# A change to a kernel

A Trainium2 kernel in raw Bass. Each change is traced through the code before it is run; then its result is given, and at the end why.

## The inputs

From the reference program:

~~~python
kernel_name = 'mk_conv_seq_d2_conv_nchw128_r2_b4e403'
~~~

The reference program's inputs, by name, type and shape:

~~~text
x: float32 [16, 64, 64, 64]
L0_conv_w1: float32 [64, 64, 3, 3]
L0_conv_b1: float32 [64]
L0_conv_w2: float32 [64, 64, 3, 3]
L0_conv_b2: float32 [64]
L1_conv_qkv_w: float32 [192, 64]
L1_conv_o1_w: float32 [64, 64]
L1_conv_o2_w: float32 [64, 64]
L1_conv_kln_w: float32 [8, 1, 8]
L1_conv_kln_b: float32 [8, 1, 8]
L1_conv_vln_w: float32 [8, 1, 8]
L1_conv_vln_b: float32 [8, 1, 8]
~~~

## The kernel

This version passes the check below. Parts that the changes do not touch are left out, as marked.

~~~python
import concourse.bass as bass
from concourse import mybir
from contextlib import ExitStack
F32 = mybir.dt.float32
F32R = mybir.dt.float32r
ALU = mybir.AluOpType
ACT = mybir.ActivationFunctionType
AX = mybir.AxisListType
IMAGES, CH, ROWS, COLS = 16, 64, 64, 64
P = 2 * CH
PAIRS = IMAGES // 2
GROUPS = ROWS // 2
SKEWED = GROUPS + 1
PIX = GROUPS * COLS
STEPS = 3
H_STEP = 1.0 / 3.0
K = 3
PADDED = COLS + 2
BANK = 512
HEADS, HD = 8, 8
KV = 2 * CH
LN_EPS = 1e-5
ONE = CH + 1
BLOCKS = PIX // P
PER_BANK = BANK // (2 * KV)
PROJ = BLOCKS // PER_BANK
PX_BANK = 2 * PER_BANK
TAILS = PIX // BANK
SIZES = ((7, 7, 7, 6, 6), (8, 8, 8, 8))
SLOTS = [(k, k % 2, (k // 2) % 2, k // 4) for k in range(4 * STEPS)]
CHUNKS = [(slot, img, conv, step, sum(SIZES[conv][:n]), size)
          for slot, img, conv, step in SLOTS for n, size in enumerate(SIZES[conv])]
NC = len(CHUNKS)
# ... lines 34 to 69 stand in the diff
              53: steps(INVERT, 0, 1) + steps(NORMALISE, 0, 0, 1) + steps(PROJECT, 1, 2, 3)}
LAST = (steps(PROJECT, 1, 4, 5) + steps(NORMALISE, 0, 2, 3) + steps(OUTER, 0, 0, 1, 2, 3) + steps(DEVIATION, 1, 0)
        + steps(PROJECT, 1, 6, 7) + steps(NORMALISE, 0, 4, 5, 6, 7) + steps(OUTER, 0, 4, 5, 6, 7)
        + steps(DEVIATION, 1, 1) + steps(INVERT, 1, 0) + steps(FOLD, 0, 0) + steps(NORMALISE, 1, 0)
        + steps(FOLD, 0, 1) + steps(NORMALISE, 1, 1) + steps(FOLD, 0, 2) + steps(INVERT, 1, 1) + steps(FOLD, 0, 3)
        + steps(NORMALISE, 1, 2) + steps(UP, 0, 0) + steps(NORMALISE, 1, 3, 4) + steps(UP, 0, 1)
        + steps(NORMALISE, 1, 5) + steps(DOWN, 0, 0) + steps(NORMALISE, 1, 6) + steps(UP, 0, 2)
        + steps(NORMALISE, 1, 7) + steps(DOWN, 0, 1) + steps(OUTER, 1, *range(PROJ)) + steps(FOLD, 1, 0)
# ... lines 78 to 87 stand in the diff
    return isinstance(i, int) and i == value
def conv_attention_kernel(nc, x, w1, b1, w2, b2, qkv_w, o1_w, o2_w, kln_w, kln_b, vln_w, vln_b, out):
    x_v = x.rearrange("(i k) c (j p) w -> i k p c j w", k=2, p=2)
    out_v = out.rearrange("(i k) c (j p) w -> i k p c j w", k=2, p=2)
    ctx = ExitStack()
    with ctx:
        def sb(name, shape, dt=F32):
            return ctx.enter_context(nc.sbuf_tensor(name, shape, dt))
        def sem(name):
            return ctx.enter_context(nc.semaphore(name))
        def pair_of(name, shape, dt=F32):
# ... lines 99 to 124 stand in the diff
        gw_lo = pair_of("gw_lo", [P, P], F32R)
        o2_hi = sb("o2_hi", [P, P], F32R)
        o2_lo = sb("o2_lo", [P, P], F32R)
        b1_col = sb("b1_col", [P, 1])
        b2_col = sb("b2_col", [P, 1])
        b2_third = sb("b2_third", [P, 1])
# ... lines 131 to 134 left out
        v_affine = sb("v_affine", [ONE, CH])
        ln_cols = sb("ln_cols", [CH, 2])
        q_w = sb("q_w", [ONE, CH])
        o1_t = sb("o1_t", [CH, CH])
        outer_sb = sb("outer_sb", [ONE, ONE])
# ... lines 140 to 155 stand in the diff
        small_ps = banks[7]
        outer_ps = small_ps[0:ONE, 0:ONE]
        half_ps = small_ps[0:ONE, 128:128 + CH]
        head_ps = small_ps[0:CH, 192:192 + CH]
        mix_ps = small_ps[0:CH, 256:256 + CH]
        gw_ps = small_ps[:, 320:320 + CH]
        w_in = [sem(f"w_in{k}") for k in range(2)]
        biases_in = sem("biases_in")
        rest_in = sem("rest_in")
        zeroed = sem("zeroed")
        ident_made = sem("ident_made")
        consts_made = sem("consts_made")
        taps_ready = sem("taps_ready")
        transposed = sem("transposed")
        w_hi_written = sem("w_hi_written")
        setup_step = sem("setup_step")
        weights_split = sem("weights_split")
# ... lines 173 to 180 stand in the diff
        x_hi_split = sem("x_hi_split")
        x_split = sem("x_split")
        proj_ready = sem("proj_ready")
        proj_taken = sem("proj_taken")
        squares_summed = sem("squares_summed")
        std_ready = sem("std_ready")
        std_eps = sem("std_eps")
        rstd_ready = sem("rstd_ready")
        normalised = sem("normalised")
        small_ready = sem("small_ready")
        gw_hi_written = sem("gw_hi_written")
        small_taken = sem("small_taken")
        up_ready = sem("up_ready")
        gelu_done = sem("gelu_done")
        g_split = sem("g_split")
# ... lines 196 to 202 stand in the diff
        REST_DMAS = 3 + 3 + 4
        TAPS_AT, TRANSPOSE_AT, SPLIT_AT = {0: 1, 5: 2}, {1: 1, 6: 2}, {2: 1, 8: 2}
        @block.sync
        def _(sp):
            def load_half(i, k, half):
                groups = slice(16 * half, 16 * half + 16)
# ... lines 209 to 213 left out
            for p in range(2):
                sp.dma_start(b1_col[CH * p:CH * p + CH, :], b1.rearrange("(c a) -> c a", a=1)).then_inc(biases_in, 16)
                sp.dma_start(b2_col[CH * p:CH * p + CH, :], b2.rearrange("(c a) -> c a", a=1)).then_inc(biases_in, 16)
            for half in range(2):
                load_half(0, 1, half)
            sp.dma_start(w_raw[1], w2.rearrange("o c y x -> o (c y x)")).then_inc(w_in[1], 16)
            qkv_v = qkv_w.rearrange("(h t d) c -> t h d c", h=HEADS, t=3)
            for t, rows in enumerate((q_w[0:CH, :], kv_rows[0:CH, :], kv_rows[CH:P, :])):
                sp.dma_start(rows, qkv_v[t]).then_inc(rest_in, 16)
            sp.dma_start(o1_rows, o1_w).then_inc(rest_in, 16)
            for r in range(2):
                sp.dma_start(o_rows[:, r, :], o2_w).then_inc(rest_in, 16)
# ... lines 226 to 232 stand in the diff
                for half in range(2):
                    load_half(i + 1, k, half)
            def store(a, k, c):
# ... lines 236 to 243 stand in the diff
                    load(i, 1)
                if stores:
                    for k in range(2):
                        for c in range(TAILS):
                            store(i - 1, k, c)
            iteration(0, True, False)
            with sp.Fori(1, PAIRS - 1) as i:
# ... lines 251 to 267 stand in the diff
            nc.gpsimd.affine_select(out=head_mask[:, :, :], in_=head_mask[:, :, :], compare_op=ALU.is_ge, fill=0.0,
                                    base=0, pattern=[[-HD, HEADS], [0, HD]], channel_multiplier=1).then_inc(zeroed, 1)
            pool.wait_ge(zeroed, 3)
            nc.gpsimd.affine_select(out=head_mask[:, :, :], in_=head_mask[:, :, :], compare_op=ALU.is_ge, fill=0.0,
                                    base=HD - 1, pattern=[[HD, HEADS], [0, HD]], channel_multiplier=-1
                                    ).then_inc(consts_made, 1)
        @block.scalar
        def _(act):
            act.dma_start(w_raw[0], w1.rearrange("o c y x -> o (c y x)")).then_inc(w_in[0], 16)
            def split_x_hi(i, k, half):
                groups = slice(16 * half, 16 * half + 16)
# ... lines 279 to 281 left out
            def split_w_hi(k):
                act.wait_ge(transposed, k + 1)
                for xx in range(K):
                    at = k * 2 * K + xx
                    nc.scalar.activation(w_hi[:, at:at + K + 1:K, :], w_ps(xx), ACT.Copy).then_inc(w_hi_written, 1)
# ... lines 287 to 290 left out
            def set_up(n):
                if n == 0:
                    for half in range(2):
                        split_x_hi(0, 1, half)
                if SPLIT_AT.get(n) == 1:
# ... lines 296 to 312 stand in the diff
                    rows = kv_last if img and uses is RING_LAST else kv
                    if kind == PROJECT:
                        done = a * 2 * PROJ + img * PROJ + k
                        act.wait_ge(proj_ready, done + 1)
                        if img and k == 0 and uses is RING_USES:
                            act.wait_ge(small_ready, a * 10 + 1)
                        ps = ring_ps[uses.index(s) % RING]
                        nc.scalar.activation(rows[:, 2 * PX_BANK * k:2 * PX_BANK * (k + 1), 0:CH],
                                             ps[:, :].rearrange("p (g c) -> p g c", c=CH), ACT.Copy)
                        if img or k >= 2:
                            act.wait_ge(squares_summed, done - 1)
                        nc.scalar.activation(squares[k % 2][:, :], ps[:, :], ACT.Square).then_inc(proj_taken, 1)
                    elif kind == DEVIATION:
                        act.wait_ge(squares_summed, a * 2 * PROJ + img * PROJ + (k + 1) * PROJ // 2)
                        half = slice(k * PROJ // 2, (k + 1) * PROJ // 2)
                        nc.scalar.activation(rstd[img][:, half, :], variance[:, half, :], ACT.Sqrt,
                                             scale=1.0 / (HD - 1)).then_inc(std_ready, 1)
                    elif kind == UP:
                        done = a * 2 * TAILS + img * TAILS + k
                        act.wait_ge(up_ready, done + 1)
                        if img or k >= 2:
                            act.wait_ge(g_split, done - 1)
                            act.wait_ge(down_ready, done - 1)
                        ps = ring_ps[uses.index(s) % RING]
                        nc.scalar.activation(g[k % 2][:, :], ps[:, :], ACT.Gelu)
# ... lines 338 to 344 stand in the diff
                    if first:
# ... lines 346 to 353 stand in the diff
            with act.Fori(1, PAIRS - 1) as i:
                iteration(i, attends=True, splits=True)
            iteration(PAIRS - 1, attends=True, splits=False)
            attention(PAIRS - 1, LAST, RING_LAST)
        @block.vector
        def _(dve):
            v = nc.vector
            steps = 0
            def link(instruction):
                nonlocal steps
                steps += 1
                instruction.then_inc(setup_step, 1)
                dve.wait_ge(setup_step, steps)
            def taps(k):
# ... lines 368 to 371 left out
                for r in range(K):
                    last = v.tensor_copy(w_taps[k][:, :, 1 + r, :], raw[:, r if k == 0 else K - 1 - r, :, :])
                return last
            def split_w_lo(k):
                for xx in range(K):
                    at = k * 2 * K + xx
                    dve.wait_ge(w_hi_written, k * K + xx + 1)
# ... lines 379 to 384 stand in the diff
                v.tensor_tensor(x_lo[k][:, groups, 1:COLS + 1], x_in[k][:, groups, :],
                                x_hi[k][:, groups, 1:COLS + 1].bitcast(F32), ALU.subtract).then_inc(x_split, 1)
            def split_small(hi, lo, value):
                link(v.tensor_copy(hi, value))
                return v.tensor_tensor(lo, value, hi.bitcast(F32), ALU.subtract)
            def set_up(n):
                if n == 0:
                    for half in range(2):
                        split_x_lo(0, 1, half)
                if TAPS_AT.get(n) == 1:
                    dve.wait_ge(biases_in, 16 * 4)
# ... lines 396 to 401 stand in the diff
                        v.memset(w[:, :].bitcast(F32), 0.0)
                    v.memset(kv_head[CH:ONE, :], 0.0)
                    v.memset(q_w[CH:ONE, :], 0.0)
                    dve.wait_ge(rest_in, 16 * REST_DMAS)
# ... lines 406 to 411 left out
                if SPLIT_AT.get(n) == 2:
# ... lines 413 to 419 left out
                    for p in range(2):
                        rows = slice(CH * p, CH * p + CH)
# ... lines 422 to 425 left out
                    v.tensor_copy(o1_t[:, :], banks[7][0:CH, KV + CH:KV + 2 * CH]).then_inc(weights_split, 1)
            dve.wait_ge(ident_made, 1)
            taps(0).then_inc(taps_ready, 1)
            for k in range(2):
                for t in (x_hi, x_lo):
                    v.memset(t[k][:, :, 0:PADDED:PADDED - 1].bitcast(F32), 0.0)
# ... lines 432 to 473 stand in the diff
                    rows = kv_last if img and uses is RING_LAST else kv
                    bank = a * 2 * PROJ + img * PROJ + k
                    tail = a * 2 * TAILS + img * TAILS + k
                    if kind == PROJECT:
                        dve.wait_ge(proj_taken, bank + 1)
                        v.tensor_reduce(variance[:, k, :], squares[k % 2][:, :].rearrange("p (h d) -> p h d", d=HD),
                                        AX.X, ALU.add).then_inc(squares_summed, 1)
                    elif kind == INVERT:
                        half = rstd[img][:, k * PROJ // 2:(k + 1) * PROJ // 2, :]
                        dve.wait_ge(std_ready, a * 4 + img * 2 + k + 1)
                        v.tensor_scalar(half, half, LN_EPS, None, ALU.add).then_inc(std_eps, 1)
                        dve.wait_ge(std_eps, a * 4 + img * 2 + k + 1)
                        v.reciprocal(half, half).then_inc(rstd_ready, 1)
                    elif kind == NORMALISE:
                        dve.wait_ge(rstd_ready, a * 4 + img * 2 + k // (PROJ // 2) + 1)
                        rows = rows[:, 2 * PX_BANK * k:2 * PX_BANK * (k + 1), 0:CH].rearrange("p g (h d) -> p g h d", d=HD)
                        scale = rstd[img][:, k, :].rearrange("p (g h a) -> p g h a", h=HEADS, a=1)
# ... lines 491 to 495 left out
                    elif kind == FOLD:
# ... lines 497 to 499 left out
                        elif k == 1:
                            v.tensor_tensor(kv_head[0:CH, :], head_ps, head_mask[:, :, :].rearrange("p h d -> p (h d)"),
                                            ALU.mult).then_inc(small_taken, 1)
                        elif k == 2:
                            v.tensor_tensor(mix[:, 0, :], mix_ps, ident2[:, 0, :], ALU.add)
                            v.tensor_tensor(mix[:, 1, :], mix_ps, ident2[:, 1, :], ALU.add).then_inc(small_taken, 1)
                        else:
                            for p in range(2):
                                rows = cols = slice(CH * p, CH * p + CH)
                                v.tensor_copy(gw_hi[img][rows, cols], gw_ps[rows, :]).then_inc(gw_hi_written, 1)
# ... lines 510 to 513 left out
                    elif kind == UP:
                        dve.wait_ge(gelu_done, tail + 1)
                        v.tensor_tensor(g_lo[k % 2][:, :], g[k % 2][:, :], g_hi[k % 2][:, :].bitcast(F32),
# ... lines 517 to 525 stand in the diff
                    if not splits and n == SLOT_END[3]:
                        v.memset(kv_last[:, :, CH:ONE], 1.0)
                    if first:
# ... lines 529 to 536 stand in the diff
            with dve.Fori(1, PAIRS - 1) as i:
                iteration(i, attends=True, splits=True)
            iteration(PAIRS - 1, attends=True, splits=False)
            attention(PAIRS - 1, LAST, RING_LAST)
        @block.tensor
        def _(pe):
            mm = nc.tensor.matmul
            def transpose_taps(k):
                pe.wait_ge(taps_ready, k + 1)
                for xx in range(K):
                    for q in range(4):
                        last = nc.tensor.transpose(w_ps(xx)[:, q // 2, CH * (q % 2):CH * (q % 2 + 1)],
                                                   w_taps[k][:, xx, q:q + 2, :].rearrange("o s c -> o (s c)"),
                                                   ident[0:CH, 0:CH])
                last.then_inc(transposed, 1)
# ... lines 552 to 562 left out
            transpose_taps(0)
            pe.wait_ge(weights_split, 1)
            def three(ps, lhs, rhs, first, last):
# ... lines 566 to 571 stand in the diff
                    pe.wait_ge(x_split, i * 4 + 2 * slot + 1 + (g0 + size >= GROUPS // 2))
                elif g0 == 0:
# ... lines 574 to 604 stand in the diff
                    kind, img, k = s
# ... lines 606 to 612 stand in the diff
                        for j in range(PER_BANK):
                            at = slice(P * (PER_BANK * k + j), P * (PER_BANK * k + j + 1))
                            to = ps[:, 2 * KV * j:2 * KV * (j + 1)]
                            mm(to, f_hi[img][:, at], kvw_hi[:, :], start=True, stop=False)
                            mm(to, f_hi[img][:, at], kvw_lo[:, :], start=False, stop=False)
                            last = mm(to, f_lo[img][:, at], kvw_hi[:, :], start=False, stop=True)
                        last.then_inc(proj_ready, 1)
                    elif kind == OUTER:
                        pe.wait_ge(normalised, a * 2 * PROJ + img * PROJ + k + 1)
                        if img and k == 0:
                            pe.wait_ge(small_taken, a * 10 + 5)
                        for j in range(PX_BANK):
                            at = 2 * (PX_BANK * k + j)
                            last = mm(outer_ps, rows[:, at, :], rows[:, at + 1, :], start=(k == 0 and j == 0),
                                      stop=(k == PROJ - 1 and j == PX_BANK - 1))
                        if k == PROJ - 1:
                            last.then_inc(small_ready, 1)
                    elif kind == FOLD:
# ... lines 631 to 635 left out
                        elif k == 2:
                            last = mm(mix_ps, kv_head[:, :], q_w[:, :], start=True, stop=True)
                        else:
                            last = mm(gw_ps, mix[:, :, :].rearrange("p r c -> p (r c)"), o1_t[:, :],
                                      start=True, stop=True)
                        last.then_inc(small_ready, 1)
                    elif kind == UP:
                        if k == 0:
                            pe.wait_ge(small_taken, a * 10 + img * 5 + 5)
                        at = slice(BANK * k, BANK * (k + 1))
                        three(ring_free(a, s, uses)[:, :], (gw_hi[img][:, :], gw_lo[img][:, :]), (f_hi[img][:, at], f_lo[img][:, at]),
                              True, True).then_inc(up_ready, 1)
                    elif kind == DOWN:
                        pe.wait_ge(g_split, tail + 1)
                        three(ring_free(a, s, uses)[:, :], (o2_hi[:, :], o2_lo[:, :]), (g_hi[k % 2][:, :], g_lo[k % 2][:, :]),
                              True, True).then_inc(down_ready, 1)
            def iteration(i, attends, splits, first=False):
                for n in range(NC):
                    convolve(i, n)
                    if first:
# ... lines 656 to 663 stand in the diff
            iteration(PAIRS - 1, attends=True, splits=False)
            attention(PAIRS - 1, LAST, RING_LAST)
_INS = ["x", "L0_conv_w1", "L0_conv_b1", "L0_conv_w2", "L0_conv_b2", "L1_conv_qkv_w", "L1_conv_o1_w", "L1_conv_o2_w",
# ... lines 667 to 681 left out
~~~

## The check

Each version is built for the chip and then run in the instruction-level simulator with its race detector on. The run must end, and the outputs must be finite and agree with the reference within bounds. A version can fail by a data race, a semaphore race, a deadlock, NaN or inf, wrong values, a read of memory that it has not written, or a refusal by the build. The simulator fills memory that was never written with NaN and refuses most reads of bytes that still belong to an earlier tile.

## Change 1, to the kernel above

~~~diff
--- before.py
+++ after.py
@@ -34,36 +34,37 @@
 SLOT_END = [sum(c[0] <= slot for c in CHUNKS) for slot in range(len(SLOTS))]
 CONV_BANKS = 3
 RING = 4
-assert NC % CONV_BANKS == 0
+QUARTERS = 4
+HALF = COLS // 2
+def winograd(n):
+    return CHUNKS[n][1] == 1 and CHUNKS[n][2] == 1
+HI_COPIES = sum(c[1] == 1 or c[2] == 1 for c in CHUNKS)
+UNITS = [1 + winograd(n) for n in range(NC)]
+UNIT = [sum(UNITS[:n]) for n in range(NC)]
+NU = sum(UNITS)
+assert NU % CONV_BANKS == 0
+DRAINS = 4
+def last_use(n):
+    mine = {(UNIT[n] + k) % DRAINS for k in range(UNITS[n])}
+    before = [(m, UNIT[m % NC], UNITS[m % NC]) for m in range(n - NC, n)]
+    return max(m for m, unit, units in before if mine & {(unit + k) % DRAINS for k in range(units)})
 X_SPLIT = {46: (0, 0), 47: (0, 1), 48: (1, 0), 49: (1, 1)}
 PROJECT, DEVIATION, INVERT, NORMALISE, OUTER, FOLD, UP, DOWN = (
     "project", "deviation", "invert", "normalise", "outer", "fold", "up", "down")
 def steps(kind, img, *numbers):
     return [(kind, img, k) for k in numbers]
-EARLY = {50: steps(PROJECT, 0, 0, 1, 2),
-         51: steps(PROJECT, 0, 3, 4, 5) + steps(DEVIATION, 0, 0),
-         52: steps(PROJECT, 0, 6, 7) + steps(DEVIATION, 0, 1) + steps(INVERT, 0, 0),
-         53: steps(INVERT, 0, 1)}
 LATE = {n: [] for n in range(NC)}
-for _k in range(PROJ):
-    LATE[_k // 2] += steps(NORMALISE, 0, _k)
-    LATE[_k // 2 + 1] += steps(OUTER, 0, _k)
-    LATE[_k + 5] += steps(PROJECT, 1, _k)
-for _half in range(2):
-    LATE[9 + 4 * _half] += steps(DEVIATION, 1, _half)
-    LATE[10 + 4 * _half] += steps(INVERT, 1, _half)
-for _k in range(PROJ):
-    _gap = 12 + _k // 2 + _k // 4
-    LATE[_gap] += steps(NORMALISE, 1, _k)
-    LATE[_gap + 1] += steps(OUTER, 1, _k)
-for _k in range(4):
-    LATE[5 + _k] += steps(FOLD, 0, _k)
-    LATE[18 + _k] += steps(FOLD, 1, _k)
-for _img, _at in ((0, 17), (1, 22)):
-    for _c in range(TAILS):
-        LATE[_at + _c] += steps(UP, _img, _c)
-    for _c in range(TAILS):
-        LATE[_at + 1 + _c] += steps(DOWN, _img, _c)
+for _kind, _img, _gaps in (
+        (PROJECT, 0, (0, 0, 1, 1, 2, 2, 3, 3)), (DEVIATION, 0, (3, 4)), (INVERT, 0, (4, 6)),
+        (NORMALISE, 0, (8, 10, 10, 11, 11, 12, 12, 13)), (OUTER, 0, (10, 11, 11, 12, 12, 13, 13, 18)),
+        (FOLD, 0, (19, 20, 21, 22)),
+        (PROJECT, 1, (18, 18, 19, 19, 20, 20, 21, 21)), (DEVIATION, 1, (21, 22)), (INVERT, 1, (22, 24)),
+        (NORMALISE, 1, (26, 28, 28, 29, 29, 30, 30, 31)), (OUTER, 1, (28, 29, 29, 30, 30, 31, 31, 32)),
+        (UP, 0, (31, 36, 37, 38)), (DOWN, 0, (36, 37, 38, 39)),
+        (FOLD, 1, (36, 37, 38, 39)),
+        (UP, 1, (39, 40, 46, 47)), (DOWN, 1, (40, 46, 47, 48))):
+    for _k, _gap in enumerate(_gaps):
+        LATE[_gap] += steps(_kind, _img, _k)
 EARLY_LAST = {50: steps(PROJECT, 0, 0, 1, 2, 3),
               51: steps(PROJECT, 0, 4, 5, 6, 7) + steps(DEVIATION, 0, 0, 1),
               52: steps(INVERT, 0, 0) + steps(PROJECT, 1, 0, 1),
@@ -78,10 +79,10 @@
         + steps(UP, 0, 3) + steps(FOLD, 1, 1) + steps(DOWN, 0, 2) + steps(FOLD, 1, 2) + steps(DOWN, 0, 3)
         + steps(FOLD, 1, 3) + steps(UP, 1, 0, 1) + steps(DOWN, 1, 0) + steps(UP, 1, 2) + steps(DOWN, 1, 1)
         + steps(UP, 1, 3) + steps(DOWN, 1, 2, 3))
-def ring_uses(early, late):
-    return [s for part in (early, late) for s in sum(part.values(), []) if s[0] in (PROJECT, UP, DOWN)]
-RING_USES = ring_uses(EARLY, LATE)
-RING_LAST = ring_uses(EARLY_LAST, {0: LAST})
+def ring_uses(todo):
+    return [s for s in todo if s[0] in (PROJECT, UP, DOWN)]
+RING_USES = ring_uses(sum(LATE.values(), []))
+RING_LAST = ring_uses(sum(EARLY_LAST.values(), []) + LAST)
 assert sorted(RING_USES) == sorted(RING_LAST)
 assert len(RING_USES) % RING == 0
 def i_is(i, value):
@@ -99,26 +100,30 @@
             return [sb(f"{name}{k}", shape, dt) for k in range(2)]
         x_in_both = sb("x_in", [P, BLOCKS * 2 * 2 * ONE])
         x_in = [x_in_both[:, PIX * k:PIX * (k + 1)].rearrange("p (j w) -> p j w", w=COLS) for k in range(2)]
-        x_res = pair_of("x_res", [P, GROUPS, COLS])
+        x_res = pair_of("x_res", [P, PIX])
         x_hi = pair_of("x_hi", [P, GROUPS, PADDED], F32R)
         x_lo = pair_of("x_lo", [P, GROUPS, PADDED], F32R)
-        t_hi = pair_of("t_hi", [P, SKEWED, PADDED], F32R)
-        t_lo = pair_of("t_lo", [P, SKEWED, PADDED], F32R)
-        drain = [sb(f"drain{k}", [P, BANK]) for k in range(CONV_BANKS)]
-        f = pair_of("f", [P, PIX])
+        t_hi = sb("t_hi", [P, SKEWED, PADDED], F32R)
+        t_lo = sb("t_lo", [P, SKEWED, PADDED], F32R)
+        v_hi = sb("v_hi", [P, QUARTERS, SKEWED, HALF], F32R)
+        v_lo = sb("v_lo", [P, QUARTERS, SKEWED, HALF], F32R)
+        drain = [sb(f"drain{k}", [P, 8, PADDED]) for k in range(DRAINS)]
+        combined = sb("combined", [P, QUARTERS * max(SIZES[0]) * HALF])
         f_hi = pair_of("f_hi", [P, PIX], F32R)
         f_lo = pair_of("f_lo", [P, PIX], F32R)
         kv = sb("kv", [P, BLOCKS * 2 * 2, ONE])
         kv_last = x_in_both[:, :].rearrange("p (g c) -> p g c", c=ONE)
-        squares = pair_of("squares", [P, BANK])
         variance = sb("variance", [P, PROJ, BANK // HD])
         rstd = pair_of("rstd", [P, PROJ, BANK // HD])
         g = pair_of("g", [P, BANK])
+        squares = g
         g_hi = pair_of("g_hi", [P, BANK], F32R)
         g_lo = pair_of("g_lo", [P, BANK], F32R)
-        y = [sb(f"y{k}", [P, BANK]) for k in range(4)]
+        y = pair_of("y", [P, BANK])
         w_hi = sb("w_hi", [P, 2 * 2 * K, P], F32R)
         w_lo = sb("w_lo", [P, 2 * 2 * K, P], F32R)
+        u_hi = sb("u_hi", [P, 2, 2, P], F32R)
+        u_lo = sb("u_lo", [P, 2, 2, P], F32R)
         kvw_hi = sb("kvw_hi", [P, 2 * KV], F32R)
         kvw_lo = sb("kvw_lo", [P, 2 * KV], F32R)
         gw_hi = pair_of("gw_hi", [P, P], F32R)
@@ -140,16 +145,16 @@
         half_affine = sb("half_affine", [ONE, CH])
         kv_head = sb("kv_head", [ONE, CH])
         mix = sb("mix", [CH, 2, CH])
-        w_raw = [f[k][0:CH, 0:CH * K * K] for k in range(2)]
-        w_taps = [f[k][0:CH, 1024:1024 + K * (K + 2) * CH].rearrange("o (x s c) -> o x s c", x=K, s=K + 2)
+        w_raw = [x_res[k][0:CH, 0:CH * K * K] for k in range(2)]
+        w_taps = [x_res[k][0:CH, 1024:1024 + K * (K + 2) * CH].rearrange("o (x s c) -> o x s c", x=K, s=K + 2)
                   for k in range(2)]
         kv_rows = squares[0][:, 0:CH]
         kv_rows2 = squares[0][:, 0:2 * CH].rearrange("o (r c) -> o r c", r=2)
         o_rows = squares[1][0:CH, 0:2 * CH].rearrange("o (r c) -> o r c", r=2)
         o1_rows = squares[1][0:CH, 2 * CH:3 * CH]
-        kvw_sum = g[0][:, 0:KV // HD]
-        kvw_mean = g[0][:, 64:64 + KV // HD]
-        kvw_centred = g[1][:, 0:KV]
+        kvw_sum = y[0][:, 0:KV // HD]
+        kvw_mean = y[0][:, 64:64 + KV // HD]
+        kvw_centred = y[1][:, 0:KV]
         banks = [ctx.enter_context(nc.psum_tensor(f"bank{k}", [P, BANK], F32)) for k in range(8)]
         conv_ps = banks[0:CONV_BANKS]
         ring_ps = banks[CONV_BANKS:CONV_BANKS + RING]
@@ -173,8 +178,10 @@
         conv_ready = sem("conv_ready")
         drained = sem("drained")
         edge_cleared = sem("edge_cleared")
+        columns_combined = sem("columns_combined")
+        pairs_combined = sem("pairs_combined")
+        quarters_combined = sem("quarters_combined")
         residual_added = sem("residual_added")
-        final_relu = sem("final_relu")
         hi_written = sem("hi_written")
         conv_out = sem("conv_out")
         x_loaded = [[sem(f"x_loaded{k}_{half}") for half in range(2)] for k in range(2)]
@@ -196,7 +203,8 @@
         down_ready = sem("down_ready")
         down_added = sem("down_added")
         y_ready = sem("y_ready")
-        stored = [sem(f"stored{k}") for k in range(4)]
+        f_hi_added = sem("f_hi_added")
+        stored = [sem(f"stored{k}") for k in range(2)]
         def w_ps(xx):
             return ring_ps[xx][:, 0:2 * P].rearrange("p (s o) -> p s o", s=2)
         block = ctx.enter_context(nc.Block())
@@ -226,7 +234,7 @@
             for k, (w, b, mat) in enumerate(((kln_w, kln_b, k_affine), (vln_w, vln_b, v_affine))):
                 sp.dma_start(ln_cols[:, k:k + 1], w.rearrange("h a d -> (h d) a")).then_inc(rest_in, 16)
                 sp.dma_start(mat[CH:ONE, :], b.rearrange("h a d -> a (h d)")).then_inc(rest_in, 16)
-            for k in range(4):
+            for k in range(2):
                 sp.sem_inc(stored[k], 32)
             def load(i, k):
                 sp.wait_ge(conv_out, i * NC + SLOT_END[2 + k])
@@ -236,8 +244,8 @@
                 sp.wait_ge(y_ready, a * 2 * TAILS + k * TAILS + c + 1)
                 for p in range(2):
                     sp.dma_start(out_v[a, k, p][:, c * 8:c * 8 + 8, :],
-                                 y[c][CH * p:CH * p + CH, :].rearrange("c (j w) -> c j w", w=COLS)
-                                 ).then_inc(stored[c], 16)
+                                 y[c % 2][CH * p:CH * p + CH, :].rearrange("c (j w) -> c j w", w=COLS)
+                                 ).then_inc(stored[c % 2], 16)
             def iteration(i, loads, stores):
                 if loads:
                     load(i, 0)
@@ -251,17 +259,18 @@
                 iteration(i, True, True)
             iteration(PAIRS - 1, False, True)
             iteration(PAIRS, False, True)
-            for k in range(4):
-                sp.wait_ge(stored[k], 32 * (1 + IMAGES))
+            for k in range(2):
+                sp.wait_ge(stored[k], 32 * (1 + IMAGES * TAILS // 2))
         @block.gpsimd
         def _(pool):
             nc.gpsimd.memset(ident[:, :], 0.0).then_inc(zeroed, 1)
             pool.wait_ge(zeroed, 1)
             nc.gpsimd.affine_select(out=ident[:, :], in_=ident[:, :], compare_op=ALU.not_equal, fill=1.0,
                                     base=0, pattern=[[-1, P]], channel_multiplier=1).then_inc(ident_made, 1)
-            for k in range(2):
-                for t in (t_hi, t_lo):
-                    nc.gpsimd.memset(t[k][:, :, 0:PADDED:PADDED - 1].bitcast(F32), 0.0).then_inc(consts_made, 1)
+            for t in (t_hi, t_lo):
+                nc.gpsimd.memset(t[:, :, 0:PADDED:PADDED - 1].bitcast(F32), 0.0).then_inc(consts_made, 1)
+            for k in range(DRAINS):
+                nc.gpsimd.memset(drain[k][:, :, 0:PADDED:PADDED - 1], 0.0).then_inc(consts_made, 1)
             nc.gpsimd.memset(kv[:, :, CH:ONE], 1.0).then_inc(consts_made, 1)
             nc.gpsimd.memset(head_mask[:, :, :], 1.0 / (ROWS * COLS)).then_inc(zeroed, 1)
             pool.wait_ge(zeroed, 2)
@@ -296,17 +305,27 @@
                     split_w_hi(1)
             def drain_conv(i, n):
                 slot, img, conv, step, g0, size = CHUNKS[n]
-                act.wait_ge(conv_ready, i * NC + n + 1)
-                if not (i_is(i, 0) and n < CONV_BANKS):
-                    act.wait_ge(conv_out, i * NC + n - CONV_BANKS + 1)
-                to, at = drain[n % CONV_BANKS][:, 0:size * COLS], conv_ps[n % CONV_BANKS][:, 0:size * COLS]
-                if conv == 0:
-                    nc.scalar.activation(to, at, ACT.Relu, bias=b1_col[:, :])
-                    nc.scalar.activation(t_hi[img][:, g0:g0 + size, 1:COLS + 1],
-                                         at.rearrange("p (j w) -> p j w", w=COLS), ACT.Relu, bias=b1_col[:, :]
-                                         ).then_inc(drained, 1)
-                else:
-                    nc.scalar.activation(to, at, ACT.Identity, bias=b2_third[:, :], scale=H_STEP).then_inc(drained, 1)
+                m = last_use(n)
+                for part in range(UNITS[n]):
+                    unit = UNIT[n] + part
+                    act.wait_ge(conv_ready, i * NU + unit + 1)
+                    if part == 0 and not (i_is(i, 0) and m < 0):
+                        act.wait_ge(conv_out, i * NC + m + 1)
+                    to = drain[unit % DRAINS][:, 0:size, 1:COLS + 1]
+                    bank = conv_ps[unit % CONV_BANKS]
+                    at = bank[:, 0:size * COLS].rearrange("p (j w) -> p j w", w=COLS)
+                    if conv == 0:
+                        if img == 0:
+                            nc.scalar.activation(to, at, ACT.Relu, bias=b1_col[:, :])
+                            to = t_hi[:, g0:g0 + size, 1:COLS + 1]
+                        nc.scalar.activation(to, at, ACT.Relu, bias=b1_col[:, :]).then_inc(drained, 1)
+                    elif img == 0:
+                        nc.scalar.activation(to, at, ACT.Identity, bias=b2_third[:, :], scale=H_STEP
+                                             ).then_inc(drained, 1)
+                    else:
+                        nc.scalar.activation(to.rearrange("p j (m c) -> p m j c", m=2),
+                                             bank[:, :].rearrange("p (m j c) -> p m j c", m=2, c=HALF), ACT.Copy,
+                                             scale=H_STEP).then_inc(drained, 1)
             def attention(a, todo, uses):
                 for s in todo:
                     kind, img, k = s
@@ -338,7 +357,7 @@
                         nc.scalar.activation(g_hi[k % 2][:, :], ps[:, :], ACT.Gelu).then_inc(gelu_done, 1)
                     elif kind == DOWN:
                         act.wait_ge(down_added, a * 2 * TAILS + img * TAILS + k + 1)
-                        nc.scalar.activation(y[k][:, :], y[k][:, :], ACT.Gelu).then_inc(y_ready, 1)
+                        nc.scalar.activation(y[k % 2][:, :], y[k % 2][:, :], ACT.Gelu).then_inc(y_ready, 1)
             def iteration(i, attends, splits, first=False):
                 for n in range(NC):
                     drain_conv(i, n)
@@ -346,8 +365,8 @@
                         set_up(n)
                     if attends:
                         attention(i - 1, LATE[n], RING_USES)
-                    attention(i, EARLY.get(n, []) if splits else EARLY_LAST.get(n, []),
-                              RING_USES if splits else RING_LAST)
+                    if not splits:
+                        attention(i, EARLY_LAST.get(n, []), RING_LAST)
                     if splits and n in X_SPLIT:
                         split_x_hi(i + 1, *X_SPLIT[n])
             iteration(0, attends=False, splits=True, first=True)
@@ -379,6 +398,17 @@
                     last = v.tensor_tensor(w_lo[:, at:at + K + 1:K, :], w_ps(xx),
                                            w_hi[:, at:at + K + 1:K, :].bitcast(F32), ALU.subtract)
                 return last
+            def transform_w():
+                outer, full = (combined[:, 2 * P * k:2 * P * (k + 1)] for k in range(2))
+                flat = [ring_ps[xx][:, 0:2 * P] for xx in range(K)]
+                dve.wait_ge(w_hi_written, 2 * K)
+                link(v.tensor_copy(outer, flat[0]))
+                link(v.tensor_tensor(outer, outer, flat[2], ALU.add))
+                for k, op in enumerate((ALU.add, ALU.subtract)):
+                    hi, lo = (u[:, k, :, :].rearrange("p s o -> p (s o)") for u in (u_hi, u_lo))
+                    link(v.tensor_tensor(full, outer, flat[1], op))
+                    link(v.tensor_scalar(hi, full, 0.5, None, ALU.mult))
+                    link(v.scalar_tensor_tensor(lo, full, 0.5, hi.bitcast(F32), ALU.mult, ALU.subtract))
             def split_x_lo(i, k, half):
                 groups = slice(16 * half, 16 * half + 16)
                 dve.wait_ge(x_hi_split, i * 4 + 2 * k + half + 1)
@@ -396,6 +426,7 @@
                     link(v.tensor_scalar(b2_third[:, :], b2_col[:, :], H_STEP, None, ALU.mult))
                     taps(1).then_inc(taps_ready, 1)
                 if SPLIT_AT.get(n) == 1:
+                    transform_w()
                     split_w_lo(1).then_inc(weights_split, 1)
                 if TAPS_AT.get(n) == 2:
                     for w in (kvw_hi, kvw_lo, *gw_hi, *gw_lo, o2_hi, o2_lo):
@@ -432,42 +463,85 @@
             split_w_lo(0).then_inc(weights_split, 1)
             for half in range(2):
                 split_x_lo(0, 0, half)
-            dve.wait_ge(consts_made, 6)
+            dve.wait_ge(consts_made, DRAINS + 4)
             def take_conv(i, n):
                 slot, img, conv, step, g0, size = CHUNKS[n]
-                dve.wait_ge(drained, i * NC + n + 1)
-                value = drain[n % CONV_BANKS][:, 0:size * COLS].rearrange("p (j w) -> p j w", w=COLS)
+                dve.wait_ge(drained, i * NU + UNIT[n] + UNITS[n])
+                block = drain[UNIT[n] % DRAINS]
+                value = block[:, 0:size, 1:COLS + 1]
                 if conv == 0:
-                    hi, lo = (t[img][:, g0:g0 + size, 1:COLS + 1] for t in (t_hi, t_lo))
-                    before = 2 * sum(c[2] == 0 for c in SLOTS[:slot])
-                    edges = 2 * sum(c[2] == 0 for c in SLOTS)
+                    before = sum(c[2] == 0 for c in SLOTS[:slot])
+                    edges = sum(c[2] == 0 for c in SLOTS)
+                    cleared = None
                     if g0 == 0:
-                        v.memset(value[CH:P, 0, :], 0.0)
-                        v.memset(hi[CH:P, 0, :].bitcast(F32), 0.0).then_inc(edge_cleared, 1)
-                        dve.wait_ge(edge_cleared, i * edges + before + 1)
+                        rows, group = slice(CH, P), 0
+                        cleared = 2 * before + 1
                     if g0 + size == SKEWED:
-                        v.memset(value[0:CH, size - 1, :], 0.0)
-                        v.memset(hi[0:CH, size - 1, :].bitcast(F32), 0.0).then_inc(edge_cleared, 1)
-                        dve.wait_ge(edge_cleared, i * edges + before + 2)
+                        rows, group = slice(0, CH), size - 1
+                        cleared = 2 * before + 2
+                    if cleared:
+                        last = v.memset(value[rows, group, :], 0.0)
+                        if img == 0:
+                            last = v.memset(t_hi[rows, g0 + group, 1:COLS + 1].bitcast(F32), 0.0)
+                        last.then_inc(edge_cleared, 1)
+                        dve.wait_ge(edge_cleared, i * 2 * edges + cleared)
+                    if img == 0:
+                        hi, lo = (t[:, g0:g0 + size, 1:COLS + 1] for t in (t_hi, t_lo))
+                    else:
+                        value = combined[:, 0:QUARTERS * size * HALF]
+                        four = value.rearrange("p (q j c) -> p q j c", q=QUARTERS, c=HALF)
+                        left, right = (block[:, 0:size, k:k + COLS].rearrange("p j (c s) -> p s j c", s=2)
+                                       for k in (0, 2))
+                        even, odd = (block[:, 0:size, 1 + k:COLS + 1:2] for k in range(2))
+                        dve.wait_ge(conv_out, i * NC + n)
+                        v.tensor_tensor(four[:, 0:4:3], left, right, ALU.subtract)
+                        v.tensor_tensor(four[:, 1], even, odd, ALU.add)
+                        v.tensor_tensor(four[:, 2], odd, even, ALU.subtract).then_inc(columns_combined, 1)
+                        nth = sum(c[1] == 1 and c[2] == 0 for c in CHUNKS[:n + 1])
+                        dve.wait_ge(columns_combined, i * sum(c[1] == 1 and c[2] == 0 for c in CHUNKS) + nth)
+                        value = value.rearrange("p (q e) -> p q e", q=QUARTERS)
+                        hi, lo = (t[:, :, g0:g0 + size, :].rearrange("p q j c -> p q (j c)") for t in (v_hi, v_lo))
+                        nth = sum(c[2] == 1 or c[1] == 1 for c in CHUNKS[:n + 1])
+                        v.tensor_copy(hi, value).then_inc(hi_written, 1)
+                        dve.wait_ge(hi_written, i * HI_COPIES + nth)
+                    v.tensor_tensor(lo, value, hi.bitcast(F32), ALU.subtract).then_inc(conv_out, 1)
+                    return
+                pixels = slice(g0 * COLS, (g0 + size) * COLS)
+                source = (x_in[img][:, g0:g0 + size, :] if step == 0 else
+                          x_res[img][:, pixels].rearrange("p (j w) -> p j w", w=COLS))
+                total = x_res[img][:, pixels].rearrange("p (j w) -> p j w", w=COLS)
+                if img == 1:
+                    m0, m1 = (value[:, :, HALF * k:HALF * (k + 1)] for k in range(2))
+                    m2, m3 = (drain[(UNIT[n] + 1) % DRAINS][:, :, 1 + HALF * k:1 + HALF * (k + 1)] for k in range(2))
+                    value = combined[:, 0:BANK].rearrange("p (q j c) -> p q j c", q=2, c=HALF)
+                    nth = sum(winograd(m) for m in range(n + 1))
+                    dve.wait_ge(conv_out, i * NC + n)
+                    v.scalar_tensor_tensor(value[:, 0], m1, b2_third[:, :], m2, ALU.add, ALU.add)
+                    v.scalar_tensor_tensor(value[:, 1], m1, b2_third[:, :], m2, ALU.add, ALU.subtract
+                                           ).then_inc(pairs_combined, 1)
+                    dve.wait_ge(pairs_combined, i * STEPS * TAILS + nth)
+                    v.tensor_tensor(value[:, 0], value[:, 0], m0, ALU.add)
+                    v.tensor_tensor(value[:, 1], value[:, 1], m3, ALU.subtract).then_inc(quarters_combined, 1)
+                    dve.wait_ge(quarters_combined, i * STEPS * TAILS + nth)
+                    v.tensor_tensor(total.rearrange("p j (c q) -> p q j c", q=2), value,
+                                    source.rearrange("p j (c q) -> p q j c", q=2), ALU.add
+                                    ).then_inc(residual_added, 1)
                 else:
-                    before = sum(c[2] for c in CHUNKS[:n])
-                    groups = slice(g0, g0 + size)
-                    pixels = slice(g0 * COLS, (g0 + size) * COLS)
-                    source = (x_in if step == 0 else x_res)[img][:, groups, :]
-                    total = x_res[img][:, groups, :] if step < STEPS - 1 else value
                     v.tensor_tensor(total, value, source, ALU.add).then_inc(residual_added, 1)
-                    dve.wait_ge(residual_added, i * sum(c[2] for c in CHUNKS) + before + 1)
-                    value = total
-                    if step == STEPS - 1:
-                        value = f[img][:, pixels]
-                        v.tensor_scalar(value, drain[n % CONV_BANKS][:, :], 0.0, None, ALU.max).then_inc(final_relu, 1)
-                        dve.wait_ge(final_relu, i * 2 * TAILS + img * TAILS + g0 // size + 1)
-                        hi, lo = f_hi[img][:, pixels], f_lo[img][:, pixels]
-                    else:
-                        hi, lo = (t[img][:, groups, 1:COLS + 1] for t in (x_hi, x_lo))
-                    v.tensor_copy(hi, value).then_inc(hi_written, 1)
-                    dve.wait_ge(hi_written, i * sum(c[2] for c in CHUNKS) + before + 1)
-                v.tensor_tensor(lo, value, hi.bitcast(F32), ALU.subtract).then_inc(conv_out, 1)
+                nth = sum(c[2] for c in CHUNKS[:n + 1])
+                dve.wait_ge(residual_added, i * sum(c[2] for c in CHUNKS) + nth)
+                nth = sum(c[2] == 1 or c[1] == 1 for c in CHUNKS[:n + 1])
+                if step < STEPS - 1:
+                    hi, lo = (t[img][:, g0:g0 + size, 1:COLS + 1] for t in (x_hi, x_lo))
+                    v.tensor_copy(hi, total).then_inc(hi_written, 1)
+                    dve.wait_ge(hi_written, i * HI_COPIES + nth)
+                    v.tensor_tensor(lo, total, hi.bitcast(F32), ALU.subtract).then_inc(conv_out, 1)
+                else:
+                    hi, lo, total = f_hi[img][:, pixels], f_lo[img][:, pixels], x_res[img][:, pixels]
+                    v.tensor_scalar(hi, total, 0.0, None, ALU.max).then_inc(hi_written, 1)
+                    dve.wait_ge(hi_written, i * HI_COPIES + nth)
+                    v.scalar_tensor_tensor(lo, total, 0.0, hi.bitcast(F32), ALU.max, ALU.subtract
+                                           ).then_inc(conv_out, 1)
             def attention(a, todo, uses):
                 for s in todo:
                     kind, img, k = s
@@ -517,9 +591,13 @@
                                         ALU.subtract).then_inc(g_split, 1)
                     elif kind == DOWN:
                         dve.wait_ge(down_ready, tail + 1)
-                        dve.wait_ge(stored[k], 32 * (a * 2 + img + 1))
-                        v.tensor_tensor(y[k][:, :], ring_ps[uses.index(s) % RING][:, :], f[img][:, BANK * k:BANK * (k + 1)],
-                                        ALU.add).then_inc(down_added, 1)
+                        dve.wait_ge(stored[k % 2], 32 * ((a * 2 + img) * TAILS // 2 + k // 2 + 1))
+                        at = slice(BANK * k, BANK * (k + 1))
+                        v.tensor_tensor(y[k % 2][:, :], ring_ps[uses.index(s) % RING][:, :],
+                                        f_hi[img][:, at].bitcast(F32), ALU.add).then_inc(f_hi_added, 1)
+                        dve.wait_ge(f_hi_added, tail + 1)
+                        v.tensor_tensor(y[k % 2][:, :], y[k % 2][:, :], f_lo[img][:, at].bitcast(F32), ALU.add
+                                        ).then_inc(down_added, 1)
             def iteration(i, attends, splits, first=False):
                 for n in range(NC):
                     take_conv(i, n)
@@ -529,8 +607,8 @@
                         set_up(n)
                     if attends:
                         attention(i - 1, LATE[n], RING_USES)
-                    attention(i, EARLY.get(n, []) if splits else EARLY_LAST.get(n, []),
-                              RING_USES if splits else RING_LAST)
+                    if not splits:
+                        attention(i, EARLY_LAST.get(n, []), RING_LAST)
                     if splits and n in X_SPLIT:
                         split_x_lo(i + 1, *X_SPLIT[n])
             iteration(0, attends=False, splits=True, first=True)
@@ -566,6 +644,19 @@
                 mm(ps, lhs[0], rhs[0], start=first, stop=False)
                 mm(ps, lhs[0], rhs[1], start=False, stop=False)
                 return mm(ps, lhs[1], rhs[0], start=False, stop=last)
+            def products(n, part):
+                g0, size = CHUNKS[n][4:]
+                for k in range(2):
+                    ps = conv_ps[(UNIT[n] + part) % CONV_BANKS][:, k * BANK // 2:(k + 1) * BANK // 2]
+                    quarter = 2 * part + k
+                    for stack in range(2):
+                        at = (2 + 1 - stack) * K + (0 if quarter == 0 else K - 1)
+                        lhs = ((w_hi[:, at, :], w_lo[:, at, :]) if quarter in (0, 3) else
+                               (u_hi[:, quarter - 1, 1 - stack, :], u_lo[:, quarter - 1, 1 - stack, :]))
+                        groups = slice(g0 + stack, g0 + stack + size)
+                        last = three(ps, lhs, (v_hi[:, quarter, groups, :], v_lo[:, quarter, groups, :]),
+                                     stack == 0, stack == 1)
+                return last
             def convolve(i, n):
                 slot, img, conv, step, g0, size = CHUNKS[n]
                 if slot < 2:
@@ -574,31 +665,38 @@
                     if i_is(i, 0) and slot == 2:
                         pe.wait_ge(weights_split, 2)
                     pe.wait_ge(conv_out, i * NC + SLOT_END[slot - 2])
-                if not (i_is(i, 0) and n < CONV_BANKS):
-                    pe.wait_ge(drained, i * NC + n - CONV_BANKS + 1)
-                hi, lo, pad = (x_hi, x_lo, 1) if conv == 0 else (t_hi, t_lo, 0)
+                for part in range(UNITS[n]):
+                    unit = UNIT[n] + part
+                    if not (i_is(i, 0) and unit < CONV_BANKS):
+                        pe.wait_ge(drained, i * NU + unit - CONV_BANKS + 1)
+                    if UNITS[n] == 2:
+                        products(n, part).then_inc(conv_ready, 1)
+                if UNITS[n] == 2:
+                    return
+                hi, lo, pad = (x_hi[img], x_lo[img], 1) if conv == 0 else (t_hi, t_lo, 0)
                 top, bottom = conv == 0 and g0 == 0, conv == 0 and g0 + size == SKEWED
                 for nth, stack in enumerate((1, 0) if top else (0, 1)):
                     skip_first, skip_last = int(top and stack == 0), int(bottom and stack == 1)
-                    ps = conv_ps[n % CONV_BANKS][:, skip_first * COLS:(size - skip_last) * COLS]
+                    ps = conv_ps[UNIT[n] % CONV_BANKS][:, skip_first * COLS:(size - skip_last) * COLS]
                     groups = slice(g0 + stack - pad + skip_first, g0 + stack - pad + size - skip_last)
                     for xx in range(K):
                         at = (conv * 2 + (stack if conv == 0 else 1 - stack)) * K + xx
                         cols = slice(xx, xx + COLS)
                         last = three(ps, (w_hi[:, at, :], w_lo[:, at, :]),
-                                     (hi[img][:, groups, cols], lo[img][:, groups, cols]),
+                                     (hi[:, groups, cols], lo[:, groups, cols]),
                                      nth == 0 and xx == 0, nth == 1 and xx == K - 1)
                 last.then_inc(conv_ready, 1)
             def ring_free(a, s, uses):
                 r = uses.index(s)
-                if r >= RING:
-                    kind, img, k = uses[r - RING]
+                if r >= RING or isinstance(a, int) and a > 0:
+                    kind, img, k = uses[r - RING] if r >= RING else RING_USES[r - RING]
+                    b = a if r >= RING else a - 1
                     if kind == PROJECT:
-                        pe.wait_ge(proj_taken, a * 2 * PROJ + img * PROJ + k + 1)
+                        pe.wait_ge(proj_taken, b * 2 * PROJ + img * PROJ + k + 1)
                     elif kind == UP:
-                        pe.wait_ge(gelu_done, a * 2 * TAILS + img * TAILS + k + 1)
+                        pe.wait_ge(gelu_done, b * 2 * TAILS + img * TAILS + k + 1)
                     else:
-                        pe.wait_ge(down_added, a * 2 * TAILS + img * TAILS + k + 1)
+                        pe.wait_ge(down_added, b * 2 * TAILS + img * TAILS + k + 1)
                 return ring_ps[r % RING]
             def attention(a, todo, uses):
                 for s in todo:
@@ -606,7 +704,8 @@
                     rows = kv_last if img and uses is RING_LAST else kv
                     tail = a * 2 * TAILS + img * TAILS + k
                     if kind == PROJECT:
-                        pe.wait_ge(conv_out, a * NC + SLOT_END[9 + img] + k // 2 + 1)
+                        chunk = SLOT_END[9 + img] + k // 2 if uses is RING_LAST else max(51, SLOT_END[9 + img] + k // 2)
+                        pe.wait_ge(conv_out, a * NC + chunk + 1)
                         if i_is(a, 0) and k == 0:
                             pe.wait_ge(weights_split, 3)
                         ps = ring_free(a, s, uses)
@@ -656,8 +755,8 @@
                         set_up(n)
                     if attends:
                         attention(i - 1, LATE[n], RING_USES)
-                    attention(i, EARLY.get(n, []) if splits else EARLY_LAST.get(n, []),
-                              RING_USES if splits else RING_LAST)
+                    if not splits:
+                        attention(i, EARLY_LAST.get(n, []), RING_LAST)
             iteration(0, attends=False, splits=True, first=True)
             with pe.Fori(1, PAIRS - 1) as i:
                 iteration(i, attends=True, splits=True)
~~~

### Trace

1. Hunks in order.
- Constants: `UNITS`, `UNIT`, `NU`, `DRAINS`, `last_use`; `EARLY` goes and `LATE` is rewritten.
- `ring_uses` takes one list.
- Buffers: `t_hi/t_lo` single, new `v_hi/v_lo`, four padded drains, `combined`, `u_hi/u_lo`; `f` gone, `squares = g`, two `y`.
- Setup aliases move to `x_res` and `y`.
- Semaphores: three "combined" ones and `f_hi_added` added, `stored` halved.
- SP: stores by `c % 2`.
- Pool: memsets of `t` and drain pads.
- ACT: `drain_conv` per unit.
- DVE: `transform_w`, `take_conv`, DOWN in two adds.
- PE: `products`, unit waits, `ring_free`, PROJECT wait.

2. Counts. Slots hold 5,5,4,4 chunks per step, so NC=54 and `SLOT_END` = 5,10,14,18,23,28,32,36,41,46,50,54. Twelve chunks take two units, so NU=66. 66 % 3 = 0 keeps the PSUM rotation whole. 66 % 4 = 2, so the drain rotation jumps between iterations: is this handled? `last_use` compares `UNIT[m % NC]` within iterations. n=0 (drain 0) gives m=-1, because chunk 53 has units 64,65 in drains 0,1. n=14 (drains 2,3) gives m=11, n=15 (drains 0,1) gives m=13. ACT waits `conv_out` at `i * NC + m + 1`, and each chunk increments it once. The jump is covered.

3. PSUM: PE waits `drained` at `i * NU + unit - CONV_BANKS + 1` before each part, ACT waits `conv_ready` per unit, DVE waits `drained` at UNIT+UNITS. For n=14: PE waits 12 and 13, DVE waits 16. The two halves of one bank are accumulated one after the other; the Trainium skill (PSUM page) says `first_mm` clears bits and not data, so the finished first half survives the second start.

4. Space, in floats: x_in 4160, x_res 4096, x_hi/x_lo 8448, t 4356, v 8448, drain 2112, combined 896, f_hi/f_lo 8192, kv 4160, variance and rstd 1536, g/g_hi/g_lo/y 4096, w 3072, u 1024, kvw/gw/o2 1280, small ones about 902. The total is 56778, or 227112 bytes. The same sum for the passing version is 225336, growth 1776 bytes. 224 KiB is 229376, leaving about 2264. The small tensors in lines 131 to 134 are estimated. The passing total already exceeds 208 KiB, so the 16 KiB scratch deduction does not apply here; it fits, narrowly.

5. Winograd mathematics. `left - right` into `four[:, 0:4:3]`: s=0 gives cols 2c minus 2c+2 (d0-d2), s=1 gives 2c+1 minus 2c+3 (d1-d3). `even` is d1, `odd` is d2, so V1=d1+d2 and V2=d2-d1. `transform_w` gives (w0+w2±w1)/2 in `u[:,0]` and `u[:,1]`. Outputs: m1+b+m2+m0 and m1+b-m2-m3, written to column 2c+q. ACT scales by H_STEP, b2_third is already scaled. Correct. The stack index `1 - stack` agrees with the s index of both `w_hi` and `u`. Group range g0+stack reaches 33, which 7+7+7+6+6 fills.

6. Pads: columns 0 and 65 of every drain are zeroed by Pool; `consts_made` is 2+4+1+1 = 8 = `DRAINS + 4`. ACT writes only columns 1 to 64, so the pads persist. Edge rows are zeroed under `edge_cleared`: 12 per iteration, waits `i * 2 * edges + cleared`, matching.

7. Can `combined` be overwritten while read? Each user first waits `conv_out, i * NC + n`, met only after the previous chunk's last read. Inside, `columns_combined` (15 per iteration), `pairs_combined` and `quarters_combined` (12) and `hi_written` (39) count their chunks. `transform_w` links each operation and ends before chunk 5. Its PSUM reads wait for all six `w_hi_written`, and each instruction takes one PSUM input. Operands have at most three free dimensions.

8. One `t` and one `v`: ACT writes `t_hi` in slot 4 after `conv_ready`, and matmuls complete in order, so slot 2's reads are over. DVE writes `v` in slot 5 under `drained`, after slot 3's matmuls. Both hold across the iteration boundary.

9. Setup aliases. `w_taps[0]` in `x_res[0]` is read before any convolution; x_res[0] is first written at chunk 10. `w_taps[1]` is transposed at n=1, x_res[1] is written at 14. 1024+960=1984 fits 2048. `kvw_sum` and its fellows moved to `y` because `kv_rows` now lies in g.

10. Does `weights_split` 3 lose its wait? PROJECT of pair 0 now runs inside the Fori with a register `a`, so `i_is(a, 0)` is false. PE still waits `conv_out >= 52`, which DVE raises long after `set_up(8)` raised `weights_split`. VectorE is FIFO, so that order stands in.

11. Ring banks with a register `a` and r<4 get no explicit wait. The last four uses are DOWN 1 1, UP 1 3, DOWN 1 2, DOWN 1 3, the final one in gap 48. PROJECT waits for chunk 51 or later of the next pair's iteration, `max(51, ...)`, after DVE has passed gap 48. DVE itself waited `gelu_done` for UP 1 3. Closed. With pair 6 or 7 the explicit wait uses b=a-1 and RING_USES[r-4], the right steps.

12. f_hi lifetime: pair a is last read by DOWN 0 3 at gap 39, while f_hi[0] is rewritten at chunk 46; DOWN 1 3 is gap 48, f_hi[1] is rewritten from 50. DVE does both, with waits on its own later instructions in between, and `down_ready` covers PE's UP reads.

13. `squares = g`: PROJECT 0 0 writes g[0] without a wait. Its last reader is DVE in UP 1 2, gap 46; ACT passed `down_added` for DOWN 1 3 at gap 48, which follows it. In the other direction, UP 0 0 follows DEVIATION 1 1, which waited for all sixteen `squares_summed`. In LAST the same order holds.

14. Deadlock in LATE: gap 18 holds OUTER 0 7, then PROJECT 1 0, whose ACT part waits `small_ready`; the producer is listed first. Gap 39: FOLD 1 3 precedes UP 1 0. UP 1 0 needs `down_ready` 3 (gap 38); UP 1 2 needs 5 (gap 40); UP 1 3 needs 6 (gap 46). Nothing waits forward.

15. Stores: wait 32*((2a+img)*2 + k//2 + 1), each store adds 32 to its parity, start 32, final 32*33. Exact. The expression applies `// 2` to a value that is a register expression inside the Fori; whether the builder accepts floor division there is not shown. `f_hi_added` counts by tail, in DOWN order.

16. Weighing: no ordering gap, arithmetic slip or stale read was found. What remains is the tight space and the `// 2`. The riskiest new access is PROJECT's write into ring banks 0 to 3 with a register `a`, closed by `max(51, SLOT_END[9 + img] + k // 2)`. The forecast is a pass.

Verdict before the run: it passes the check (chance of passing: 84 in 100).

### Result

The version passed the check.

## Why change 1 passed

A near version failed with a data race:

~~~text
RaceCondition: Single-core race (core 0)
WRITE(combined) without proper synchronization with prior op READ(combined) which is DVE instruction #35, but this WRITE is only synchronized with DVE instructions through #34.
Prior Instruction I-1687 : DVE TensorScalarPtr wait:S[setup_step]>=5 out=[dt.float32r@u_lo_set:[[512, 128], [1, 256]]] in=[dt.float32@combined_set+256:[[896, 128], [1, 256]], 0.5, dt.float32@u_hi_set:[[512, 128], [1, 256]]] op0=AluOpType.mult reverse0=False op1=AluOpType.subtract reverse1=False apply_transpose=False is_tensor_scalar_addr=False is_scalar_tensor_tensor=True is_tensor_tensor_scan=False negate_second_output=False 
[cut]
~~~

From that version to this one:

~~~diff
--- before.py
+++ after.py
@@ -402,4 +402,5 @@
                 outer, full = (combined[:, 2 * P * k:2 * P * (k + 1)] for k in range(2))
                 flat = [ring_ps[xx][:, 0:2 * P] for xx in range(K)]
+                dve.wait_ge(w_hi_written, 2 * K)
                 link(v.tensor_copy(outer, flat[0]))
                 link(v.tensor_tensor(outer, outer, flat[2], ALU.add))
@@ -408,6 +409,5 @@
                     link(v.tensor_tensor(full, outer, flat[1], op))
                     link(v.tensor_scalar(hi, full, 0.5, None, ALU.mult))
-                    last = v.scalar_tensor_tensor(lo, full, 0.5, hi.bitcast(F32), ALU.mult, ALU.subtract)
-                return last
+                    link(v.scalar_tensor_tensor(lo, full, 0.5, hi.bitcast(F32), ALU.mult, ALU.subtract))
             def split_x_lo(i, k, half):
                 groups = slice(16 * half, 16 * half + 16)
@@ -427,6 +427,6 @@
                     taps(1).then_inc(taps_ready, 1)
                 if SPLIT_AT.get(n) == 1:
-                    split_w_lo(1)
-                    transform_w().then_inc(weights_split, 1)
+                    transform_w()
+                    split_w_lo(1).then_inc(weights_split, 1)
                 if TAPS_AT.get(n) == 2:
                     for w in (kvw_hi, kvw_lo, *gw_hi, *gw_lo, o2_hi, o2_lo):
@@ -494,4 +494,5 @@
                                        for k in (0, 2))
                         even, odd = (block[:, 0:size, 1 + k:COLS + 1:2] for k in range(2))
+                        dve.wait_ge(conv_out, i * NC + n)
                         v.tensor_tensor(four[:, 0:4:3], left, right, ALU.subtract)
                         v.tensor_tensor(four[:, 1], even, odd, ALU.add)
@@ -515,4 +516,5 @@
                     value = combined[:, 0:BANK].rearrange("p (q j c) -> p q j c", q=2, c=HALF)
                     nth = sum(winograd(m) for m in range(n + 1))
+                    dve.wait_ge(conv_out, i * NC + n)
                     v.scalar_tensor_tensor(value[:, 0], m1, b2_third[:, :], m2, ALU.add, ALU.add)
                     v.scalar_tensor_tensor(value[:, 1], m1, b2_third[:, :], m2, ALU.add, ALU.subtract
~~~

The place that could most easily have broken is the reuse of the new scratch buffer `combined`. In `transform_w`, `full` is read by the operation that writes `lo`, and the next trip of the loop writes `full` again. Here that read stands in `link(v.scalar_tensor_tensor(lo, full, 0.5, ...))`, so `dve.wait_ge(setup_step, steps)` passes before the rewrite.

The near version left it unlinked. Its message names I-1687, DVE instruction #35: it waits for `setup_step` >= 5, reads `combined_set+256` and writes `u_lo_set` at offset 0, which is the first trip's `lo`. The racing write is not printed. It is likely the second trip's `link(v.tensor_tensor(full, outer, flat[1], op))`, synchronised only through #34, the linked `hi` operation.

The deciding rule comes from the message: queue order on DVE does not satisfy the race detector, and the reader's completion must be covered by a wait or an explicit drain. The same rule covers the later reuses. `dve.wait_ge(conv_out, i * NC + n)` stands before the first `combined` write of both the column combination and the pair combination, and `conv_out` reaches that value only when the preceding chunk's last operation is done. The near version lacked those two waits as well, but its reported race is the earlier one in `transform_w`, so no run shows what they alone prevent. The repair also added `dve.wait_ge(w_hi_written, 2 * K)` and moved `transform_w` ahead of `split_w_lo(1)`; neither waits for the read that the message names. The Trainium skill (VectorE page) gives measurements of stale same-engine reads after writes, not of this write after a read, so harm on a chip is not settled.

The trace in hindsight. The forecast was right. Step 7 decided it: it names both guards of `combined`, the `conv_out` wait and "`transform_w` links each operation". Recounted: 15 `columns_combined`, 12 `pairs_combined` and 39 `hi_written` per iteration, NU = 66, a last `stored` value of 32*33. Step 16 ranks the ring banks as the riskiest access, while the near run broke at `combined`.

Step 4 rests partly on left-out lines, with about 902 floats for small tensors, and step 15 left open whether the builder takes `// 2` on a register expression. The pass settles both: the tensors fit and the expression builds. It also clears steps 10 and 11 in the simulator, but not on a chip.

To carry over. When a change adds one scratch buffer that successive Vector instructions rewrite, check that the last reader of each use is covered by a wait or an explicit drain before the next write, including between trips of a short setup loop.
